# A change to a kernel

A Trainium2 kernel in Tile. Each change is traced through the code before it is run; then its result is given, and at the end why.

## The kernel

This version passes the check below.

~~~python
import math
from contextlib import ExitStack
from itertools import chain
import numpy as np
import concourse.bass as bass
import concourse.tile as tile
from concourse import mybir
from concourse.bass import ds
from concourse.masks import make_identity
from concourse._compat import with_exitstack
F32 = mybir.dt.float32
BF = mybir.dt.bfloat16
FR = mybir.dt.float32r
I32 = mybir.dt.int32
U8 = mybir.dt.uint8
AF = mybir.ActivationFunctionType
ALU = mybir.AluOpType
PSUM = bass.MemoryType.PSUM
DRAM = bass.MemoryType.DRAM
P = 128
S = 512
D = 512
KC = D // P
H = 16
HD = 32
A = 128
NE0 = 16
NE2 = 8
FF = 2048
NF = FF // P
MASKED = -1.0e30
ORDER = mybir.DependencyInfo(mybir.DependencyClass.NoSync, mybir.DependencyReason.DATA)
JW = P + 2
EV = 4
LAG = 2
BEHIND = 2
AHEAD = 3
BACKS = {1: (0,), 2: (1,), 3: (2,), 5: (3,), 6: (4,)}
LO1, LO2 = "vv", "gg"
def run(main, *others):
    for n, _ in enumerate(main):
        for start, every, g in others:
            if n >= start and (n - start) % every == 0:
                next(g, None)
    for _, _, g in others:
        for _ in g:
            pass
class K:
    def __init__(self, tc, ins, outs, nb):
        self.tc, self.nc, self.i, self.o, self.nb = tc, tc.nc, ins, outs, nb
    def split(self, hi, lo, src, hi_eng="v", lo_eng="v"):
        nc = self.nc
        if hi_eng == "v":
            nc.vector.tensor_copy(hi, src)
        else:
            nc.scalar.activation(hi, src, AF.Copy)
        eng = nc.vector if lo_eng == "v" else nc.gpsimd
        return eng.tensor_tensor(lo, src, hi.bitcast(F32), ALU.subtract)
    def mm3(self, ps, terms, start=True, stop=True):
        n = len(terms)
        for t, (lh, ll, rh, rl) in enumerate(terms):
            mm = self.nc.tensor.matmul
            mm(ps, lh, rh, start=start and t == 0, stop=False)
            mm(ps, lh, rl, start=False, stop=False)
            mm(ps, ll, rh, start=False, stop=stop and t == n - 1)
    def setup(self, cp):
        nc, tc, i, nb = self.nc, self.tc, self.i, self.nb
        self.ident = cp.tile([P, P], F32, name="ident")
        make_identity(nc, self.ident)
        self.mhalf = cp.tile([P, KC], F32, name="mhalf")
        nc.gpsimd.memset(self.mhalf, -0.5)
        self.cols = cp.tile([P, i["cols"].shape[1]], F32, name="cols")
        nc.sync.dma_start(self.cols, i["cols"])
        c = self.cols
        self.c_downb, self.c_bada = c[:, 0:1], c[:, 1:9]
        self.c_bq, self.c_bk, self.c_bv, self.c_bo = c[:, 9:13], c[:, 13:17], c[:, 17:21], c[:, 21:25]
        self.c_b1, self.c_b2, self.c_g2, self.c_beta2 = c[:, 25:41], c[:, 41:45], c[:, 45:49], c[:, 49:53]
        ti = cp.tile([P, 3, nb], I32, name="ti")
        for n, k in enumerate(("tok0", "tok1", "tok2")):
            nc.sync.dma_start(ti[:, n, :], i[k].unsqueeze(0).to_broadcast([P, nb]))
        tf = cp.tile([P, 3, nb], F32, name="tf")
        nc.vector.tensor_copy(tf, ti)
        w = cp.tile([P, 4, nb], F32, name="tw")
        self.valid = cp.tile([P, nb], F32, name="valid")
        self.invalid = cp.tile([P, nb], F32, name="invalid")
        nc.vector.tensor_scalar(w[:, 0, :], tf[:, 0, :], 0.0, None, ALU.is_ge)
        nc.vector.tensor_scalar(w[:, 1, :], tf[:, 0, :], float(NE0), None, ALU.is_lt)
        nc.vector.tensor_tensor(self.valid, w[:, 0, :], w[:, 1, :], ALU.mult)
        nc.vector.tensor_scalar(self.invalid, self.valid, -1.0, 1.0, ALU.mult, ALU.add)
        self.idx = cp.tile([P, 2, nb], I32, name="idx")
        nc.vector.tensor_scalar(w[:, 2, :], tf[:, 0, :], 0.0, float(NE0 - 1), ALU.max, ALU.min)
        nc.vector.tensor_copy(self.idx[:, 0, :], w[:, 2, :])
        nc.vector.tensor_scalar(w[:, 3, :], tf[:, 2, :], 0.0, float(NE2), ALU.is_lt, ALU.mult)
        nc.vector.tensor_tensor(w[:, 3, :], w[:, 3, :], tf[:, 2, :], ALU.add)
        nc.vector.tensor_scalar(w[:, 3, :], w[:, 3, :], 0.0, float(NE2 - 1), ALU.max, ALU.min)
        nc.vector.tensor_copy(self.idx[:, 1, :], w[:, 3, :])
        dt = cp.tile([P, nb], F32, name="dt")
        nc.sync.dma_start(dt, i["dt"].unsqueeze(0).to_broadcast([P, nb]))
        self.b1s = cp.tile([P, NF], F32, name="b1s")
        nc.vector.tensor_scalar(self.b1s, self.c_b1, 0.851, None, ALU.mult)
        self.hdt = cp.tile([P, nb], F32, name="hdt")
        nc.vector.tensor_scalar(self.hdt, dt, 0.5, None, ALU.mult)
        self.tf = tf
        self.ada = cp.tile([P, 8, nb], F32, name="ada")
    def embed(self, sp, pp):
        nc, i, nb = self.nc, self.i, self.nb
        t = self.tf[:, 1, :]
        wada = []
        for n in range(2):
            w = sp.tile([P, KC, D], F32, tag="wst", bufs=2, name=f"wada{n}")
            nc.sync.dma_start(w, i["w_ada"][:, n * D : (n + 1) * D].rearrange("(c p) n -> p c n", p=P))
            wada.append(w)
        freq = sp.tile([P, 2], F32, name="freq")
        nc.sync.dma_start(freq, i["freq"])
        q = sp.tile([P, 4, nb], F32, name="q")
        qh = sp.tile([P, nb], FR, name="qh")
        v = nc.vector
        v.tensor_scalar(q[:, 0, :], t, 0.01, None, ALU.mult)
        v.tensor_copy(qh, q[:, 0, :])
        v.tensor_tensor(q[:, 1, :], q[:, 0, :], qh.bitcast(F32), ALU.subtract)
        v.scalar_tensor_tensor(q[:, 2, :], qh.bitcast(F32), -100.0, t, ALU.mult, ALU.add)
        v.scalar_tensor_tensor(q[:, 2, :], q[:, 1, :], -100.0, q[:, 2, :], ALU.mult, ALU.add)
        v.scalar_tensor_tensor(q[:, 3, :], q[:, 2, :], 0.01, q[:, 0, :], ALU.mult, ALU.add)
        v.tensor_scalar(q[:, 3, :], q[:, 3, :], 4000.0, None, ALU.mult)
        e = sp.tile([P, KC, nb], F32, name="e")
        k = sp.tile([P, KC, nb], F32, name="k")
        r = sp.tile([P, KC, nb], F32, name="r")
        for cc in range(KC):
            v.tensor_scalar(e[:, cc, :], q[:, 3, :], freq[:, cc % 2 : cc % 2 + 1], None, ALU.mult)
        big = 12582912.0
        for hf, quarter in ((0, 0.0), (1, 0.25)):
            sl = slice(2 * hf, 2 * hf + 2)
            v.tensor_scalar(k[:, sl, :], e[:, sl, :], float(np.float32(1.0 / (2.0 * math.pi))), quarter, ALU.mult, ALU.add)
        v.tensor_scalar(k, k, big, None, ALU.add)
        v.tensor_scalar(k, k, big, None, ALU.subtract)
        p1 = 6.28125
        p2 = float(np.float32(math.floor((2.0 * math.pi - p1) * 2.0**22) / 2.0**22))
        p3 = float(np.float32(2.0 * math.pi - p1 - p2))
        v.scalar_tensor_tensor(r, k, -p1, e, ALU.mult, ALU.add)
        v.scalar_tensor_tensor(r, k, -p2, r, ALU.mult, ALU.add)
        v.scalar_tensor_tensor(r, k, -p3, r, ALU.mult, ALU.add)
        v.tensor_scalar(r[:, 2:4, :], r[:, 2:4, :], math.pi / 2.0, None, ALU.add)
        pi = float(np.nextafter(np.float32(math.pi), np.float32(0)))
        v.tensor_scalar(r, r, -pi, pi, ALU.max, ALU.min)
        em = sp.tile([P, KC, nb], F32, name="em")
        nc.scalar.activation(em, r, AF.Sin)
        nc.scalar.activation(em, em, AF.Silu)
        for m in range(8):
            ps = pp.tile([P, nb], F32, tag="ps", bufs=6, name=f"ada{m}")
            for kc in range(KC):
                nc.tensor.matmul(ps, wada[m // 4][:, kc, m % 4 * P : (m % 4 + 1) * P], em[:, kc, :], start=kc == 0, stop=kc == KC - 1)
            v.tensor_scalar(self.ada[:, m, :], ps, self.c_bada[:, m : m + 1], None, ALU.add)
        v.tensor_scalar(self.ada[:, 0:4, :], self.ada[:, 0:4, :], 1.0, None, ALU.add)
    def setup_grids(self):
        nc, i = self.nc, self.i
        g, sp = nc.gpsimd, self.sp
        self.grid = []
        for jc in range(4):
            t = []
            for n, tag in enumerate(("u", "ym", "yp", "vp", "vm")):
                t.append(sp.tile([P, 4, JW], F32, tag=tag, bufs=1, name=f"gin{jc}_{n}"))
                nc.sync.dma_start(t[n], i["grids"][jc][:, n])
            b2, b0, a0, b1, a1 = t
            o = sp.tile([P, 6, 4, JW], F32, tag="gr", bufs=1, name=f"gout{jc}")
            g.tensor_scalar(o[:, 0], b2, 0.5, 0.0, ALU.mult, ALU.add)
            g.tensor_tensor(o[:, 1], b0, a0, ALU.subtract)
            g.tensor_tensor(o[:, 2], b0, a0, ALU.add)
            g.tensor_tensor(o[:, 3], b1, a1, ALU.subtract)
            g.tensor_tensor(o[:, 4], b1, a1, ALU.add)
            g.tensor_tensor(o[:, 5], b0, b1, ALU.add)
            g.tensor_scalar(o[:, 5], o[:, 5], -2.0, 0.0, ALU.mult, ALU.add)
            d = self.dp.tile([P, 6, 4, JW], F32, name=f"grid{jc}")
            nc.sync.dma_start(d, o)
            self.grid.append(d)
            yield
    def rstd(self, pool, mv, eps, name):
        nc = self.nc
        n = mv.shape[1]
        ve = pool.tile([P, n], F32, tag="ve", name=f"ve_{name}")
        nc.vector.tensor_scalar(ve, mv[:, :, 1], eps, None, ALU.add)
        rs = pool.tile([P, n], F32, tag="rs", name=f"rs_{name}")
        nc.gpsimd.tensor_tensor(rs, ve, self.mhalf[:, 0:n], ALU.pow)
        return rs
    def phase_a1(self, kp):
        nc, tc, i, nb, dp = self.nc, self.tc, self.i, self.nb, self.dp
        v, s, g, pe, sy = nc.vector, nc.scalar, nc.gpsimd, nc.tensor, nc.sync
        self.x1_d, self.qk_d, self.v_d = [], [], []
        with ExitStack() as es:
            sp = es.enter_context(tc.tile_pool(name="a1", bufs=1))
            pp = es.enter_context(tc.tile_pool(name="a1ps", bufs=1, space=PSUM))
            def weight(wp, name, src, shape, scale=None):
                st = sp.tile([P, 4, D], F32, tag="wst", bufs=2, name=f"st_{name}")
                view = st if len(shape) == 3 and shape[1] == 4 and shape[2] == D else None
                if view is None:
                    n = shape[1] * (shape[2] if len(shape) == 3 else 1)
                    view = st.rearrange("p a b -> p (a b)")[:, 0:n]
                    if len(shape) == 3:
                        view = view.rearrange("p (a b) -> p a b", a=shape[1])
                sy.dma_start(view, src)
                if scale is not None:
                    v.tensor_scalar(view, view, scale, None, ALU.mult)
                hi = wp.tile(shape, FR, name=f"{name}h")
                lo = wp.tile(shape, FR, name=f"{name}l")
                self.split(hi, lo, view, "s", "v")
                return hi, lo
            dnh, dnl = weight(sp, "dn", i["downT"].rearrange("(c p) a -> p c a", p=P), [P, KC, A])
            uph, upl = weight(sp, "up", i["upT"], [P, D])
            qs = 1.0 / math.sqrt(HD)
            wsrc = lambda n: i[n].rearrange("(c p) n -> p c n", p=P)
            upb = sp.tile([P, D], F32, name="upb")
            sy.dma_start(upb, i["upb"].unsqueeze(0).to_broadcast([P, D]))
            gb = sp.tile([P, D], F32, name="gb")
            sy.dma_start(gb, i["ln0g"].unsqueeze(0).to_broadcast([P, D]))
            bb = sp.tile([P, D], F32, name="bb")
            sy.dma_start(bb, i["ln0b"].unsqueeze(0).to_broadcast([P, D]))
            bqs = kp.tile([P, KC], F32, name="bqs")
            v.tensor_scalar(bqs, self.c_bq, qs, None, ALU.mult)
            W = {}
            def front(b):
                xT = sp.tile([P, KC, S], F32, tag="xT", bufs=1, name=f"xT{b}")
                sy.dma_start(xT, i["xT"][b].rearrange("(c p) t -> p c t", p=P))
                xh = sp.tile([P, KC, S], FR, tag="xh", bufs=1, name=f"xh{b}")
                xl = sp.tile([P, KC, S], FR, tag="xl", bufs=1, name=f"xl{b}")
                for kc in range(KC):
                    self.split(xh[:, kc, :], xl[:, kc, :], xT[:, kc, :], "s", "v" if kc % 2 else "g")
                we = sp.tile([P, A], F32, tag="we", bufs=2, name=f"we{b}")
                ec = sp.tile([P, 2], F32, tag="ec", bufs=2, name=f"ec{b}")
                r = sy.value_load(self.idx[0:1, 0, b : b + 1], min_val=0, max_val=NE0 - 1)
                sy.dma_start(we, i["exW"][ds(r, 1)].rearrange("e p n -> p (e n)"))
                sy.dma_start(ec, i["exb"][ds(r, 1)].rearrange("e p n -> p (e n)"))
                t0 = sp.tile([P, A], F32, tag="wi", bufs=1, name=f"wi{b}")
                v.tensor_scalar(t0, self.ident, self.invalid[:, b : b + 1], None, ALU.mult)
                v.scalar_tensor_tensor(we, we, self.valid[:, b : b + 1], t0, ALU.mult, ALU.add)
                eb = sp.tile([P, 1], F32, tag="eb", bufs=2, name=f"eb{b}")
                v.scalar_tensor_tensor(eb, ec[:, 0:1], self.valid[:, b : b + 1], ec[:, 1:2], ALU.mult, ALU.add)
                weh = sp.tile([P, A], FR, tag="weh", bufs=2, name=f"weh{b}")
                wel = sp.tile([P, A], FR, tag="wel", bufs=2, name=f"wel{b}")
                self.split(weh, wel, we)
                ps = pp.tile([P, S], F32, tag="ps", bufs=6, name=f"dn{b}")
                self.mm3(ps, [(dnh[:, kc], dnl[:, kc], xh[:, kc], xl[:, kc]) for kc in range(KC)])
                h = sp.tile([P, S], F32, tag="h", bufs=2, name=f"h{b}")
                s.activation(h, ps, AF.Gelu, bias=self.c_downb)
                hh = sp.tile([P, S], FR, tag="hh", bufs=2, name=f"hh{b}")
                hl = sp.tile([P, S], FR, tag="hl", bufs=2, name=f"hl{b}")
                self.split(hh, hl, h)
                ps = pp.tile([P, S], F32, tag="ps", bufs=6, name=f"ex{b}")
                self.mm3(ps, [(weh, wel, hh, hl)])
                eh = sp.tile([P, S], FR, tag="hh", bufs=2, name=f"eh{b}")
                el = sp.tile([P, S], FR, tag="hl", bufs=2, name=f"el{b}")
                s.activation(eh, ps, AF.Identity, bias=eb)
                v.scalar_tensor_tensor(el, ps, eb, eh.bitcast(F32), ALU.add, ALU.subtract)
                xn = sp.tile([P, 4, D], F32, tag="xn", bufs=2, name=f"xn{b}")
                sy.dma_start(xn, i["x"][b].rearrange("(t p) d -> p t d", p=P))
                st = sp.tile([P, 4, 6], F32, tag="st", bufs=2, name=f"st{b}")
                mv = sp.tile([P, 4, 2], F32, tag="mv", bufs=2, name=f"mv{b}")
                for t in range(4):
                    g.tensor_tensor(xn[:, t, :], xn[:, t, :], upb, ALU.add)
                    ps = pp.tile([P, S], F32, tag="ps", bufs=6, name=f"up{b}_{t}")
                    tk = slice(t * P, (t + 1) * P)
                    self.mm3(ps, [(eh[:, tk], el[:, tk], uph, upl)])
                    v.tensor_tensor(xn[:, t, :], ps, xn[:, t, :], ALU.add)
                    v.bn_stats(st[:, t, :], xn[:, t, :])
                    v.bn_aggr(mv[:, t, :], st[:, t, :])
                rs = self.rstd(sp, mv, 1e-5, f"a{b}")
                st1 = sp.tile([P, 4, 6], F32, tag="st", bufs=2, name=f"st1{b}")
                mv1 = sp.tile([P, 4, 2], F32, tag="mv", bufs=2, name=f"mv1{b}")
                for t in range(4):
                    z = xn[:, t, :]
                    v.scalar_tensor_tensor(z, z, mv[:, t, 0:1], gb, ALU.subtract, ALU.mult)
                    v.scalar_tensor_tensor(z, z, rs[:, t : t + 1], bb, ALU.mult, ALU.add)
                    v.bn_stats(st1[:, t, :], z)
                    v.bn_aggr(mv1[:, t, :], st1[:, t, :])
                if b == 0:
                    self.embed(sp, pp)
                rs1 = self.rstd(sp, mv1, 1e-5, f"b{b}")
                nm1 = sp.tile([P, 4], F32, tag="nm1", bufs=2, name=f"nm1{b}")
                v.scalar_tensor_tensor(nm1, mv1[:, :, 0], -1.0, rs1, ALU.mult, ALU.mult)
                for t in range(4):
                    z = xn[:, t, :]
                    g.tensor_scalar(z, z, rs1[:, t : t + 1], nm1[:, t : t + 1], ALU.mult, ALU.add)
                x1h = kp.tile([P, KC, S], FR, tag="x1h", bufs=AHEAD, name=f"x1h{b}")
                x1l = kp.tile([P, KC, S], FR, tag="x1l", bufs=AHEAD, name=f"x1l{b}")
                x1_d = dp.tile([P, KC, S], F32, name=f"x1_d{b}")
                for dc in range(KC):
                    pt = pp.tile([P, S], F32, tag="tr", bufs=2, name=f"tr{b}_{dc}")
                    for t in range(4):
                        pe.transpose(pt[:, t * P : (t + 1) * P], xn[:, t, dc * P : (dc + 1) * P], self.ident)
                    x1 = sp.tile([P, S], F32, tag="x1", bufs=2, name=f"x1{b}_{dc}")
                    s.activation(x1, pt, AF.Identity, bias=self.ada[:, 4 + dc, b : b + 1], scale=self.ada[:, dc, b : b + 1])
                    self.split(x1h[:, dc, :], x1l[:, dc, :], x1)
                    sy.dma_start(x1_d[:, dc, :], x1)
                self.x1_d.append(x1_d)
                made[b] = x1h, x1l
            self.bqs, self.W, made = bqs, {}, {}
            for b in range(nb):
                front(b)
                if b == 0:
                    for n in "qkv":
                        self.W[n] = weight(kp, f"w{n}", i[f"w{n}"].rearrange("(c p) n -> p c n", p=P), [P, KC, D], qs if n == "q" else None)
                for c in BACKS.get(b, ()):
                    bank = lambda name: pp.tile([P, S], F32, tag="ps", bufs=6, name=name)
                    run(self.back(c, made.pop(c), kp, bank))
            return made
    def back(self, b, x1, kp, bank):
        nc, dp = self.nc, self.dp
        v, s, sy = nc.vector, nc.scalar, nc.sync
        x1h, x1l = x1
        qk_d = dp.tile([H, 3, HD, 2, S], F32, name=f"qk_d{b}")
        for n, (w, bias) in enumerate((("q", self.bqs), ("k", self.c_bk))):
            wh, wl = self.W[w]
            for m in range(KC):
                cs = slice(m * P, (m + 1) * P)
                ps = bank(f"{w}{b}_{m}")
                for kc in range(KC):
                    self.mm3(ps, [(wh[:, kc, cs], wl[:, kc, cs], x1h[:, kc], x1l[:, kc])], kc == 0, kc == KC - 1)
                    yield
                ph = kp.tile([P, S], FR, tag="ph", bufs=2, name=f"{w}h{b}_{m}")
                pl = kp.tile([P, S], FR, tag="pl", bufs=2, name=f"{w}l{b}_{m}")
                s.activation(ph, ps, AF.Identity, bias=bias[:, m : m + 1])
                v.scalar_tensor_tensor(pl, ps, bias[:, m : m + 1], ph.bitcast(F32), ALU.add, ALU.subtract)
                for j, part in enumerate((ph, ph, pl) if n == 0 else (ph, pl, ph)):
                    sy.dma_start(qk_d[4 * m : 4 * m + 4, j, :, n], part.bitcast(F32))
        self.qk_d.append(qk_d)
        v_d = dp.tile([P, 4, D], F32, name=f"v_d{b}")
        wh, wl = self.W["v"]
        for t in range(4):
            tk = slice(t * P, (t + 1) * P)
            ps = bank(f"v{b}_{t}")
            for kc in range(KC):
                self.mm3(ps, [(x1h[:, kc, tk], x1l[:, kc, tk], wh[:, kc], wl[:, kc])], kc == 0, kc == KC - 1)
                yield
            vt = kp.tile([P, D], F32, tag="vt", bufs=2, name=f"vt{b}_{t}")
            s.activation(vt, ps, AF.Copy)
            sy.dma_start(v_d[:, t, :], vt)
        self.v_d.append(v_d)
    def launch(self):
        nb, tc = self.nb, self.tc
        self.n_ev = self.n_bank = self.n_side = self.n_pair = 0
        self.acc = self.last_func = None
        none = iter(())
        manual = lambda es: es.enter_context(tc.manual_schedule(engines={mybir.EngineType.PE}))
        with ExitStack() as es:
            with ExitStack() as before:
                kp = before.enter_context(tc.tile_pool(name="kp", bufs=1, side="right"))
                x1 = self.phase_a1(kp)
                self.ap = es.enter_context(tc.tile_pool(name="at", bufs=1, reuse_waits="tile"))
                self.pp = es.enter_context(tc.tile_pool(name="mps", bufs=1, space=PSUM, reuse_waits="tile"))
                manual(es)
                backs = chain.from_iterable(self.back(b, x1[b], kp, self.side_bank) for b in sorted(x1))
                run(backs, (0, 1, self.attention(0)))
            self.sp = es.enter_context(tc.tile_pool(name="m", bufs=1, side="right", reuse_waits="tile"))
            run(self.project(0))
            run(self.enter1(0))
            leave = none
            for b in range(nb):
                more = b + 1 < nb
                run(
                    self.layer1(b),
                    (0, 1, self.attention(b + 1) if more else none),
                    (12, 8, leave),
                    (16, 24, none if b else self.setup_grids()),
                )
                self.leave1(b)
                run(self.project(b + 1) if more else none)
                run(
                    self.layer2(b),
                    (8, 6, self.enter1(b + 1) if more else none),
                    (16, 8, self.layer3(b - 1) if b else none),
                )
                leave = self.leave2(b)
                next(leave)
            run(leave)
            run(self.layer3(nb - 1))
    def side_bank(self, name):
        self.n_side += 1
        return self.pp.tile([P, S], F32, tag=f"acc{self.n_side % 2}", bufs=1, name=name)
    def bank(self, shape, name):
        self.n_bank += 1
        n = self.n_bank % 6
        tag = "s" if self.acc is not None or n < 3 else ("acc2", "acc3", "h")[n - 3]
        return self.pp.tile(shape, F32, tag=tag, bufs=3 if tag == "s" else 1, name=name)
    def op_pair(self, name):
        self.n_pair += 1
        pool = self.ap if self.n_pair % 2 else self.sp
        return [pool.tile([P, KC, S], FR, tag=f"x{t}", bufs=1, name=f"{name}{t}") for t in "hl"]
    def attention(self, b):
        after = self.last_func
        nc, i, sp, pp = self.nc, self.i, self.ap, self.pp
        v, s, g, pe, sy = nc.vector, nc.scalar, nc.gpsimd, nc.tensor, nc.sync
        mk = sp.tile([P, 4, S], U8, tag="mk", bufs=1, name=f"mk{b}")
        sy.dma_start(mk, i["mask"][b].rearrange("(c p) k -> p c k", p=P))
        mn = sp.tile([P, 4, S], BF, tag="mn", bufs=1, name=f"mn{b}")
        g.tensor_scalar(mn, mk, MASKED, 0.0, ALU.mult, ALU.add)
        ch, cl = self.ctx = self.op_pair(f"ctx{b}")
        tiles = [(m, hf, h, c) for m in range(KC) for hf in range(2) for h in range(4) for c in range(2)]
        vts, qks, group = {}, {}, {}
        def scores(m, hf, h, c):
            nonlocal after, fs
            if (hf, h, c) == (0, 0, 0):
                vt = vts[m] = sp.tile([P, 4, P], F32, tag="vt", bufs=2, name=f"vt{b}_{m}")
                sy.dma_start(vt, self.v_d[b][:, :, m * P : (m + 1) * P])
            if (hf, c) == (0, 0):
                t = qks[m, h] = sp.tile([96, 2, S], FR, tag="qk", bufs=5, name=f"qk{b}_{m}_{h}")
                sy.dma_start(t.bitcast(F32), self.qk_d[b][4 * m + h].rearrange("j d n t -> (j d) n t"))
            if (h, c) == (0, 0):
                group[m, hf] = (
                    sp.tile([P, 4, 2], F32, tag="nmx", bufs=2, name=f"nmx{b}_{m}_{hf}"),
                    sp.tile([P, 2, 4], F32, tag="sm", bufs=3, name=f"sm{b}_{m}_{hf}"),
                    [],
                )
            nmx, sm, pts = group[m, hf]
            if c == 0:
                pts.append(sp.tile([P, 4, 256], F32, tag="pT", bufs=6, name=f"pT{b}_{m}_{hf}_{h}"))
                fs = sp.tile([P, 2, S], F32, tag="fs", bufs=2, name=f"fs{b}_{m}_{h}_{hf}")
                fsrc = i["fside"][b, 4 * m + h, hf * 256 : (hf + 1) * 256]
                sy.dma_start(fs, fsrc.rearrange("(c p) k -> p c k", p=P))
            qc = 2 * hf + c
            nm = f"{b}_{m}_{h}_{qc}"
            t = qks[m, h]
            g.tensor_tensor(fs[:, c, :], fs[:, c, :], mn[:, qc, :], ALU.add)
            ps = self.bank([P, S], f"sc{nm}")
            pe.matmul(ps, t[:, 0, qc * P : (qc + 1) * P], t[:, 1, :], start=True, stop=True)
            sb = sp.tile([P, S], F32, tag="sb", bufs=2, name=f"sb{nm}")
            v.tensor_tensor_reduce(sb, ps, fs[:, c, :], -1.0, 3.0e38, ALU.add, ALU.min, nmx[:, h, c : c + 1])
            pr = sp.tile([P, S], F32, tag="pr", bufs=BEHIND + 1, name=f"pr{nm}")
            ex = s.activation(pr, sb, AF.Exp, bias=nmx[:, h, c : c + 1], scale=-1.0, accum_out=sm[:, c, h : h + 1])
            if after is not None:
                self.tc.add_manual_dep(ex.ins, after.ins.name, ORDER, reason="one table after the other")
                after = None
            return pr
        def transposed(pr, m, hf, h, c):
            pt = self.bank([P, 4, P], f"pt{b}_{m}_{hf}_{h}_{c}")
            for kc in range(4):
                pe.transpose(pt[:, kc, :], pr[:, kc * P : (kc + 1) * P], self.ident)
            dst = group[m, hf][2][h][:, :, c * P : (c + 1) * P]
            if self.n_ev % EV == EV - 1:
                v.tensor_copy(dst, pt)
            else:
                s.activation(dst, pt, AF.Copy)
            self.n_ev += 1
        def weighted(m, hf):
            nm = f"{b}_{m}_{hf}"
            _, sm, pts = group.pop((m, hf))
            av = self.bank([P, 256], f"av{nm}")
            for kc in range(4):
                for h in range(4):
                    hs = slice(h * HD, (h + 1) * HD)
                    pe.matmul(av[hs, :], vts[m][:, kc, hs], pts[h][:, kc, :], start=kc == 0, stop=kc == 3)
            ri = sp.tile([P, 2, 4], F32, tag="ri", bufs=2, name=f"ri{nm}")
            v.reciprocal(ri, sm)
            rb = sp.tile([P, 2, 4, HD], F32, tag="rb", bufs=1, name=f"rb{nm}")
            v.tensor_copy(rb, ri.unsqueeze(3).to_broadcast([P, 2, 4, HD]))
            pR = self.bank([P, 2, P], f"pR{nm}")
            for c in range(2):
                pe.transpose(pR[:, c, :], rb[:, c].rearrange("p h d -> p (h d)"), self.ident)
            R = sp.tile([P, 256], F32, tag="R", bufs=1, name=f"R{nm}")
            s.activation(R, pR.rearrange("p c q -> p (c q)"), AF.Copy)
            ct = sp.tile([P, 256], F32, tag="ct", bufs=1, name=f"ct{nm}")
            v.tensor_tensor(ct, av, R, ALU.mult)
            qs = slice(hf * 256, (hf + 1) * 256)
            bv = self.c_bv[:, m : m + 1]
            s.activation(ch[:, m, qs], ct, AF.Identity, bias=bv)
            v.scalar_tensor_tensor(cl[:, m, qs], ct, bv, ch[:, m, qs].bitcast(F32), ALU.add, ALU.subtract)
        fs, waiting = None, []
        for n, tl in enumerate(tiles):
            waiting.append((scores(*tl), *tl))
            yield
            if len(waiting) > BEHIND:
                transposed(*waiting.pop(0))
            if n % 8 == 3 and n > 8:
                weighted(*tiles[n - 8][:2])
            yield
        for tl in waiting:
            transposed(*tl)
            yield
        weighted(*tiles[-1][:2])
        yield
    def stream(self, name, src, lo="gg"):
        sp = self.sp
        out = []
        for k in range(2):
            wt = sp.tile([P, 512], F32, tag=f"wt{k}", bufs=2, name=f"wt{name}_{k}")
            self.nc.sync.dma_start(wt, src[:, 512 * k : 512 * (k + 1)])
            wh = sp.tile([P, 512], FR, tag=f"wh{k}", bufs=2, name=f"wh{name}_{k}")
            wl = sp.tile([P, 512], FR, tag=f"wl{k}", bufs=2, name=f"wl{name}_{k}")
            self.split(wh, wl, wt, "s", lo[k])
            out.append((wh, wl))
        return out
    def norm(self, b, src, cols, eps):
        nc, sp, pp = self.nc, self.sp, self.pp
        zt = sp.tile([P, 4, D], F32, tag="zt", bufs=2, name=f"zt{b}_{eps}")
        st = sp.tile([P, 4, 6], F32, tag="st", bufs=2, name=f"st{b}_{eps}")
        mv = sp.tile([P, 4, 2], F32, tag="mv", bufs=2, name=f"mv{b}_{eps}")
        for t in range(4):
            pt = self.bank([P, S], f"nt{b}_{eps}_{t}")
            for dc in range(KC):
                nc.tensor.transpose(pt[:, dc * P : (dc + 1) * P], src[:, dc, cols(t)], self.ident)
            nc.scalar.activation(zt[:, t, :], pt, AF.Copy)
            nc.vector.bn_stats(st[:, t, :], zt[:, t, :])
            nc.vector.bn_aggr(mv[:, t, :], st[:, t, :])
            yield
        return zt, mv, self.rstd(sp, mv, eps, f"m{b}_{eps}")
    def project(self, b):
        nc, sp, pp = self.nc, self.sp, self.pp
        v, sy = nc.vector, nc.sync
        ch, cl = self.ctx
        x2 = sp.tile([P, KC, S], F32, tag="x2", bufs=1, name=f"x2_{b}")
        for dc in range(KC):
            if dc % 2 == 0:
                w = self.stream(f"o{b}_{dc}", self.i["wo"][dc // 2])
            wh, wl = w[dc % 2]
            x1 = sp.tile([P, S], F32, tag="ht", bufs=2, name=f"x1r{b}_{dc}")
            sy.dma_start(x1, self.x1_d[b][:, dc, :])
            ps = self.bank([P, S], f"wo{b}_{dc}")
            self.mm3(ps, [(wh[:, kc * P : (kc + 1) * P], wl[:, kc * P : (kc + 1) * P], ch[:, kc], cl[:, kc]) for kc in range(KC)])
            v.scalar_tensor_tensor(x2[:, dc, :], ps, self.c_bo[:, dc : dc + 1], x1, ALU.add, ALU.add)
            yield
        self.x2 = x2
    def enter1(self, b):
        nc, sp, pp, x2 = self.nc, self.sp, self.pp, self.x2
        v, s, pe = nc.vector, nc.scalar, nc.tensor
        zt, mv, rs = yield from self.norm(b, x2, lambda t: slice(t * P, (t + 1) * P), 1e-5)
        for _ in range(LAG):
            yield
        hh, hl = self.op_pair(f"h{b}")
        for t in range(4):
            z = zt[:, t, :]
            v.tensor_scalar(z, z, mv[:, t, 0:1], rs[:, t : t + 1], ALU.subtract, ALU.mult)
        for dc in range(KC):
            pt = self.bank([P, S], f"hT{b}_{dc}")
            for t in range(4):
                pe.transpose(pt[:, t * P : (t + 1) * P], zt[:, t, dc * P : (dc + 1) * P], self.ident)
            ht = sp.tile([P, S], F32, tag="ht", bufs=2, name=f"ht{b}_{dc}")
            s.activation(ht, pt, AF.Identity, bias=self.c_beta2[:, dc : dc + 1], scale=self.c_g2[:, dc : dc + 1])
            self.split(hh[:, dc, :], hl[:, dc, :], ht)
            yield
        self.entered = x2, hh, hl
    def ffn(self, nm, xh, xl, wsrc, bcols, func):
        nc, sp, pp = self.nc, self.sp, self.pp
        acc = self.acc = [pp.tile([P, S], F32, tag=f"acc{dc}", bufs=1, name=f"acc{nm}_{dc}") for dc in range(KC)]
        def second(f, w, gh, gl):
            wh, wl = w
            for dc in range(KC):
                cs = slice(dc * P, (dc + 1) * P)
                self.mm3(acc[dc], [(wh[:, cs], wl[:, cs], gh, gl)], f == 0, f == NF - 1)
                yield
        late = None
        for f in range(NF):
            (wh, wl), w2 = self.stream(f"{nm}_{f}", wsrc(f), LO1 if func is None else LO2)
            ps = pp.tile([P, S], F32, tag="h", bufs=1, name=f"h{nm}_{f}")
            for kc in range(KC):
                cs = slice(kc * P, (kc + 1) * P)
                self.mm3(ps, [(wh[:, cs], wl[:, cs], xh[:, kc], xl[:, kc])], kc == 0, kc == KC - 1)
                if kc < KC - 1:
                    yield
            gt = sp.tile([P, S], F32, tag="gt", bufs=1, name=f"g{nm}_{f}")
            bias = bcols[:, f : f + 1]
            if func is None:
                at = nc.scalar.activation(gt, ps, AF.Tanh, bias=self.b1s[:, f : f + 1], scale=0.851)
                nc.gpsimd.tensor_scalar(gt, gt, 0.5, 0.5, ALU.mult, ALU.add)
                nc.vector.scalar_tensor_tensor(gt, ps, bias, gt, ALU.add, ALU.mult)
            else:
                at = nc.scalar.activation(gt, ps, func, bias=bias)
            gh = sp.tile([P, S], FR, tag="gh", bufs=2, name=f"gh{nm}_{f}")
            gl = sp.tile([P, S], FR, tag="gl", bufs=2, name=f"gl{nm}_{f}")
            self.behind = self.split(gh, gl, gt)
            yield
            if late is not None:
                yield from second(*late)
            late = (f, w2, gh, gl)
        self.last_func = at
        yield from second(*late)
    def layer1(self, b):
        self.res, hh, hl = self.entered
        return self.ffn(f"1_{b}", hh, hl, lambda f: self.i["wf1"][f], self.c_b1, None)
    def leave1(self, b):
        sp, v = self.sp, self.nc.vector
        acc, x2 = self.acc, self.res
        xh, xl = self.op_pair(f"x3{b}")
        for dc in range(KC):
            x3 = sp.tile([P, S], F32, tag="ht", bufs=2, name=f"x3_{b}_{dc}")
            v.scalar_tensor_tensor(x3, acc[dc], self.c_b2[:, dc : dc + 1], x2[:, dc, :], ALU.add, ALU.add)
            self.split(xh[:, dc, :], xl[:, dc, :], x3)
        self.x3 = xh, xl
    def layer2(self, b):
        i, sp, sy = self.i, self.sp, self.nc.sync
        xh, xl = self.x3
        r = sy.value_load(self.idx[0:1, 1, b : b + 1], min_val=0, max_val=NE2 - 1)
        ec = sp.tile([P, NF + KC], F32, tag="ec", bufs=2, name=f"ec_{b}")
        sy.dma_start(ec, i["e2c"][ds(r, 1)].rearrange("e p n -> p (e n)"))
        self.e2 = r, ec
        return self.ffn(f"2_{b}", xh, xl, lambda f: i["wf2"][ds(r, 1), f].rearrange("e p n -> p (e n)"), ec, AF.Gelu)
    def leave2(self, b):
        nc, i, sp = self.nc, self.i, self.sp
        v, sy = nc.vector, nc.sync
        acc, (xh, xl), (r, ec) = self.acc, self.x3, self.e2
        rT = sp.tile([P, KC, S], F32, tag="zt", bufs=2, name=f"rT{b}")
        for dc in range(KC):
            bo = ec[:, NF + dc : NF + dc + 1]
            v.scalar_tensor_tensor(rT[:, dc, :], acc[dc], bo, xh[:, dc, :].bitcast(F32), ALU.add, ALU.add)
        for dc in range(KC):
            v.tensor_tensor(rT[:, dc, :], rT[:, dc, :], xl[:, dc, :].bitcast(F32), ALU.add)
        yield
        f, mv, rs = yield from self.norm(b, rT, lambda t: slice(t, None, 4), 1e-12)
        gb = []
        for n in range(2):
            t = sp.tile([P, D], F32, tag="ht", bufs=2, name=f"gb{b}_{n}")
            sy.dma_start(t, i["e2g"][ds(r, 1), n].to_broadcast([P, D]))
            gb.append(t)
        for t in range(4):
            z = f[:, t, :]
            v.scalar_tensor_tensor(z, z, mv[:, t, 0:1], gb[0], ALU.subtract, ALU.mult)
        for t in range(4):
            z = f[:, t, :]
            v.scalar_tensor_tensor(z, z, rs[:, t : t + 1], gb[1], ALU.mult, ALU.add)
        self.f = f
    def beyond(self, dst, Z, Y, sign, sl, shape, name):
        v = self.nc.vector
        w = [self.sp.tile(shape, F32, tag=f"by{n}", bufs=1, name=f"by{n}{name}") for n in range(2)]
        w, u = (x[sl] for x in w)
        tt, stt = v.tensor_tensor, v.scalar_tensor_tensor
        tt(w, Z(0), Y(0), ALU.add)
        tt(w, w, Z(2), ALU.add)
        tt(w, w, Y(2), ALU.add)
        stt(w, w, 4.0, Z(3), ALU.mult, ALU.subtract)
        tt(w, w, Y(3), ALU.subtract)
        stt(w, Z(1), -6.0, w, ALU.mult, ALU.add)
        stt(w, Y(1), -6.0, w, ALU.mult, ALU.add)
        tt(u, Z(0), Y(0), ALU.subtract)
        tt(u, u, Z(1), ALU.subtract)
        tt(u, u, Y(1), ALU.add)
        stt(u, u, 3.0, Z(2), ALU.mult, ALU.add)
        tt(u, u, Y(2), ALU.subtract)
        stt(w, u, float(sign), w, ALU.mult, ALU.add)
        v.tensor_scalar(dst, w, 0.5, None, ALU.mult)
    def layer3(self, b):
        nc, sp, f = self.nc, self.sp, self.f
        v, g, sy = nc.vector, nc.gpsimd, nc.sync
        tile_ = lambda shape, tag, jc, bufs=1: sp.tile(shape, F32, tag=tag, bufs=bufs, name=f"{tag}{b}_{jc}")
        for jc in range(4):
            c0 = jc * P
            gr = tile_([P, 6, 4, JW], "gr", jc)
            sy.dma_start(gr, self.grid[jc])
            l0, l1 = (1 if jc == 0 else 0), (JW - 1 if jc == 3 else JW)
            fw = f[:, :, c0 - 1 + l0 : c0 - 1 + l1]
            fo = f[:, :, c0 : c0 + P]
            own = slice(1, JW - 1)
            u = tile_([P, 4, JW], "u", jc)
            at = v.tensor_tensor(u[:, :, l0:l1], gr[:, 0, :, l0:l1], fw, ALU.mult)
            self.tc.add_manual_dep(at.ins, self.behind.ins.name, ORDER, reason="fills the second layer's time")
            for edge, o in ((0, 1), (JW - 1, -1)):
                if (edge == 0 and jc == 0) or (edge and jc == 3):
                    x = lambda k: u[:, :, edge + k * o : edge + k * o + 1]
                    v.tensor_tensor(x(0), x(1), x(2), ALU.subtract)
                    v.scalar_tensor_tensor(x(0), x(0), 3.0, x(3), ALU.mult, ALU.add)
            dd = tile_([P, 4, P], "dd", jc)
            v.tensor_tensor(dd, u[:, :, 2:JW], u[:, :, 0:P], ALU.subtract)
            vp = tile_([P, 5, P], "vp", jc)
            vm = tile_([P, 5, P], "vm", jc)
            v.tensor_tensor(vp[:, 0:4], gr[:, 1, :, own], fo, ALU.mult)
            v.tensor_tensor(vp[:, 0:4], vp[:, 0:4], dd, ALU.add)
            v.tensor_tensor(vm[:, 1:5], gr[:, 2, :, own], fo, ALU.mult)
            v.tensor_tensor(vm[:, 1:5], vm[:, 1:5], dd, ALU.subtract)
            yield
            s0, s1 = slice(0, 1), slice(96, 128)
            self.beyond(vm[s0, 0, :], lambda k: vm[s0, k + 1, :], lambda k: vp[s0, k, :], 1, s0, [P, P], f"t{b}_{jc}")
            lg = tile_([P, P], "lg", jc)
            self.beyond(lg[s1, :], lambda k: vm[s1, 4 - k, :], lambda k: vp[s1, 3 - k, :], -1, s1, [P, P], f"l{b}_{jc}")
            sy.dma_start(vm[1:P, 0, :], vm[0 : P - 1, 4, :])
            sy.dma_start(vp[0 : P - 1, 4, :], vp[1:P, 0, :])
            sy.dma_start(vp[P - 1 : P, 4, :], lg[P - 1 : P, :])
            yield
            ym = tile_([P, 4, JW], "ym", jc)
            yp = tile_([P, 4, JW], "yp", jc)
            v.tensor_tensor(ym[:, :, 1:l1], gr[:, 3, :, 1:l1], f[:, :, c0 : c0 - 1 + l1], ALU.mult)
            v.tensor_tensor(yp[:, :, l0 : JW - 1], gr[:, 4, :, l0 : JW - 1], f[:, :, c0 - 1 + l0 : c0 + P], ALU.mult)
            al = (slice(None),)
            if jc == 0:
                c = lambda x: (lambda k: x[:, :, 1 + k])
                self.beyond(yp[:, :, 0], c(yp), c(ym), 1, al, [P, 4], f"f{b}")
            if jc == 3:
                c = lambda x: (lambda k: x[:, :, JW - 2 - k])
                self.beyond(ym[:, :, JW - 1], c(yp), c(ym), -1, al, [P, 4], f"r{b}")
            a = tile_([P, 4, P], "a", jc, 2)
            g.tensor_tensor(a, gr[:, 5, :, own], fo, ALU.mult)
            g.tensor_tensor(a, a, vp[:, 1:5], ALU.add)
            g.tensor_tensor(a, a, vm[:, 0:4], ALU.add)
            v.tensor_tensor(dd, ym[:, :, 2:JW], yp[:, :, 0:P], ALU.add)
            v.tensor_tensor(a, a, dd, ALU.add)
            v.scalar_tensor_tensor(a, a, self.hdt[:, b : b + 1], fo, ALU.mult, ALU.add)
            v.tensor_scalar(a, a, 0.0, None, ALU.max)
            sy.dma_start(self.o["out"][b].rearrange("(p i) d -> p i d", i=4)[:, :, c0 : c0 + P], a)
            yield
@with_exitstack
def tile_kernel(ctx: ExitStack, tc: tile.TileContext, ins, outs, nb):
    k = K(tc, ins, outs, nb)
    cp = ctx.enter_context(tc.tile_pool(name="const", bufs=1))
    k.dp = ctx.enter_context(tc.tile_pool(name="dram", bufs=1, space=DRAM))
    k.setup(cp)
    k.launch()
    return k
def _layout(n):
    c = np.ascontiguousarray
    col = lambda a: a.reshape(-1, P).T
    j = lambda *a: np.concatenate(a, axis=-1)
    w = lambda w1, w2: j(
        w1.reshape(w1.shape[:-2] + (KC, P, NF, P)).swapaxes(-4, -2).reshape(w1.shape[:-2] + (NF, P, KC * P)),
        w2.reshape(w2.shape[:-2] + (NF, P, D)),
    )
    half = D // 2
    freq = np.exp(np.arange(half, dtype=np.float32) * np.float32(-math.log(10000.0) / (half - 1))).astype(np.float32)
    e2 = lambda a: a.reshape(NE2, -1, P).swapaxes(1, 2)
    g = {k: np.asarray(a) for k, a in n.items()}
    L0 = lambda k: g["L0_cond_" + k]
    L1 = lambda k: g["L1_cond_" + k]
    L2 = lambda k: g["L2_cond_" + k]
    ag, bg = g["L3_cond_A_grid"], g["L3_cond_B_grid"]
    at = np.clip(np.arange(4)[:, None] * P - 1 + np.arange(JW)[None], 0, S - 1)
    grids = np.stack([bg[2], bg[0], ag[0], bg[1], ag[1]])[:, :, at].reshape(5, P, 4, 4, JW).transpose(3, 1, 0, 2, 4)
    out = {
        "x": g["x"],
        "xT": g["x"].swapaxes(1, 2),
        "tok0": g["itok_B_0_15"],
        "tok1": g["itok_B_34_63"],
        "tok2": g["itok_B_0_7"],
        "dt": g["condB_dt"],
        "fside": g["fside_Bx16xSxS_0"],
        "mask": g["mask_Bx1xSxS_bk0"][:, 0],
        "downT": L0("down_W").T,
        "upT": L0("up_W").T,
        "upb": L0("up_b"),
        "exW": L0("expert_W").swapaxes(1, 2),
        "exb": np.stack([L0("expert_b"), L0("domain_emb")], axis=-1),
        "ln0g": L0("ln_gamma"),
        "ln0b": L0("ln_beta"),
        "w_ada": L1("W_ada"),
        "wq": L1("Wq"),
        "wk": L1("Wk"),
        "wv": L1("Wv"),
        "wo": L1("Wo").reshape(KC, P, 2, 2, P).transpose(2, 1, 3, 0, 4).reshape(2, P, 1024),
        "wf1": w(L1("W1"), L1("W2")),
        "wf2": w(L2("Wi"), L2("Wo")),
        "e2c": j(e2(L2("bi")), e2(L2("bo"))),
        "e2g": np.stack([L2("gamma"), L2("beta")], axis=1),
        "cols": j(
            col(L0("down_b")), col(L1("b_ada")), col(L1("bq")), col(L1("bk")), col(L1("bv")), col(L1("bo")),
            col(L1("b1")), col(L1("b2")), col(L1("g2")), col(L1("beta2")),
        ),
        "freq": freq.reshape(2, P).T,
        "grids": grids,
    }
    return {k: c(a) for k, a in out.items()}
def kernel(**inputs):
    import concourse.bacc as bacc
    from concourse.bass_utils import run_bass_kernel_spmd as run
    nc = bacc.Bacc("TRN2", target_bir_lowering=False, num_devices=1)
    arrays = {f"in_{k}": a for k, a in _layout(inputs).items()}
    ins = {
        k[3:]: nc.dram_tensor(k, a.shape, mybir.dt.from_np(a.dtype), kind="ExternalInput").ap() for k, a in arrays.items()
    }
    shape = inputs["x"].shape
    outs = {"out": nc.dram_tensor("out", shape, F32, kind="ExternalOutput").ap()}
    with tile.TileContext(nc, schedule_with_timeline_sim=True) as tc:
        tile_kernel(tc, ins, outs, shape[0])
    r = run(nc, [arrays], core_ids=[0])
    return r.results[0]["out"]
~~~

## The check

Each version is built for the chip and then run in the instruction-level simulator with its race detector on. The run must end, and the outputs must be finite and agree with the reference within bounds. A version can fail by a data race, a semaphore race, a deadlock, NaN or inf, wrong values, a read of memory that it has not written, or a refusal by the build. The simulator fills memory that was never written with NaN and refuses most reads of bytes that still belong to an earlier tile. Tile gives a tile its slot at its first write; tiles of one tag take their slots in the order in which the code first writes them, while other ready work may be reordered; a deadlock over slots is found when the kernel is built.

## Change 1, to the kernel above

~~~diff
--- before.py
+++ after.py
@@ -35,7 +35,7 @@
 LAG = 2
 BEHIND = 2
 AHEAD = 3
-BACKS = {1: (0,), 2: (1,), 3: (2,), 5: (3,), 6: (4,)}
+STEPS = [0, 0, 49, 48, 48, 48, 48, 32]
 LO1, LO2 = "vv", "gg"
 def run(main, *others):
     for n, _ in enumerate(main):
@@ -146,7 +146,7 @@
         nc.scalar.activation(em, r, AF.Sin)
         nc.scalar.activation(em, em, AF.Silu)
         for m in range(8):
-            ps = pp.tile([P, nb], F32, tag="ps", bufs=6, name=f"ada{m}")
+            ps = pp.tile([P, nb], F32, tag="ps", bufs=3, name=f"ada{m}")
             for kc in range(KC):
                 nc.tensor.matmul(ps, wada[m // 4][:, kc, m % 4 * P : (m % 4 + 1) * P], em[:, kc, :], start=kc == 0, stop=kc == KC - 1)
             v.tensor_scalar(self.ada[:, m, :], ps, self.c_bada[:, m : m + 1], None, ALU.add)
@@ -155,9 +155,10 @@
         nc, i = self.nc, self.i
         g, sp = nc.gpsimd, self.sp
         self.grid = []
+        self.edge_d = [[[self.dp.tile([1, 8 * P], F32, name=f"edge{n}{jc}{e}") for e in range(2)] for jc in range(4)] for n in range(2)]
         for jc in range(4):
             t = []
-            for n, tag in enumerate(("u", "ym", "yp", "vp", "vm")):
+            for n, tag in enumerate(("u", "ym", "yp", "vv", "lg")):
                 t.append(sp.tile([P, 4, JW], F32, tag=tag, bufs=1, name=f"gin{jc}_{n}"))
                 nc.sync.dma_start(t[n], i["grids"][jc][:, n])
             b2, b0, a0, b1, a1 = t
@@ -206,7 +207,6 @@
             dnh, dnl = weight(sp, "dn", i["downT"].rearrange("(c p) a -> p c a", p=P), [P, KC, A])
             uph, upl = weight(sp, "up", i["upT"], [P, D])
             qs = 1.0 / math.sqrt(HD)
-            wsrc = lambda n: i[n].rearrange("(c p) n -> p c n", p=P)
             upb = sp.tile([P, D], F32, name="upb")
             sy.dma_start(upb, i["upb"].unsqueeze(0).to_broadcast([P, D]))
             gb = sp.tile([P, D], F32, name="gb")
@@ -236,14 +236,14 @@
                 weh = sp.tile([P, A], FR, tag="weh", bufs=2, name=f"weh{b}")
                 wel = sp.tile([P, A], FR, tag="wel", bufs=2, name=f"wel{b}")
                 self.split(weh, wel, we)
-                ps = pp.tile([P, S], F32, tag="ps", bufs=6, name=f"dn{b}")
+                ps = pp.tile([P, S], F32, tag="ps", bufs=3, name=f"dn{b}")
                 self.mm3(ps, [(dnh[:, kc], dnl[:, kc], xh[:, kc], xl[:, kc]) for kc in range(KC)])
                 h = sp.tile([P, S], F32, tag="h", bufs=2, name=f"h{b}")
                 s.activation(h, ps, AF.Gelu, bias=self.c_downb)
                 hh = sp.tile([P, S], FR, tag="hh", bufs=2, name=f"hh{b}")
                 hl = sp.tile([P, S], FR, tag="hl", bufs=2, name=f"hl{b}")
                 self.split(hh, hl, h)
-                ps = pp.tile([P, S], F32, tag="ps", bufs=6, name=f"ex{b}")
+                ps = pp.tile([P, S], F32, tag="ps", bufs=3, name=f"ex{b}")
                 self.mm3(ps, [(weh, wel, hh, hl)])
                 eh = sp.tile([P, S], FR, tag="hh", bufs=2, name=f"eh{b}")
                 el = sp.tile([P, S], FR, tag="hl", bufs=2, name=f"el{b}")
@@ -255,7 +255,7 @@
                 mv = sp.tile([P, 4, 2], F32, tag="mv", bufs=2, name=f"mv{b}")
                 for t in range(4):
                     g.tensor_tensor(xn[:, t, :], xn[:, t, :], upb, ALU.add)
-                    ps = pp.tile([P, S], F32, tag="ps", bufs=6, name=f"up{b}_{t}")
+                    ps = pp.tile([P, S], F32, tag="ps", bufs=3, name=f"up{b}_{t}")
                     tk = slice(t * P, (t + 1) * P)
                     self.mm3(ps, [(eh[:, tk], el[:, tk], uph, upl)])
                     v.tensor_tensor(xn[:, t, :], ps, xn[:, t, :], ALU.add)
@@ -292,15 +292,20 @@
                 self.x1_d.append(x1_d)
                 made[b] = x1h, x1l
             self.bqs, self.W, made = bqs, {}, {}
+            banks = [lambda name: pp.tile([P, S], F32, tag="kq", bufs=3, name=name)]
+            bank = lambda name: banks[-1](name)
+            backs = chain.from_iterable(self.back(b, made.pop(b), kp, bank) for b in range(nb))
             for b in range(nb):
-                front(b)
+                with tc.high_priority(1000):
+                    front(b)
                 if b == 0:
                     for n in "qkv":
-                        self.W[n] = weight(kp, f"w{n}", i[f"w{n}"].rearrange("(c p) n -> p c n", p=P), [P, KC, D], qs if n == "q" else None)
-                for c in BACKS.get(b, ()):
-                    bank = lambda name: pp.tile([P, S], F32, tag="ps", bufs=6, name=name)
-                    run(self.back(c, made.pop(c), kp, bank))
-            return made
+                        src = i[f"w{n}"].rearrange("(c p) n -> p c n", p=P)
+                        self.W[n] = weight(kp, f"w{n}", src, [P, KC, D], qs if n == "q" else None)
+                for _ in range(STEPS[b]):
+                    next(backs)
+            banks.append(self.side_bank)
+            return backs
     def back(self, b, x1, kp, bank):
         nc, dp = self.nc, self.dp
         v, s, sy = nc.vector, nc.scalar, nc.sync
@@ -310,10 +315,11 @@
             wh, wl = self.W[w]
             for m in range(KC):
                 cs = slice(m * P, (m + 1) * P)
-                ps = bank(f"{w}{b}_{m}")
                 for kc in range(KC):
+                    yield
+                    if kc == 0:
+                        ps = bank(f"{w}{b}_{m}")
                     self.mm3(ps, [(wh[:, kc, cs], wl[:, kc, cs], x1h[:, kc], x1l[:, kc])], kc == 0, kc == KC - 1)
-                    yield
                 ph = kp.tile([P, S], FR, tag="ph", bufs=2, name=f"{w}h{b}_{m}")
                 pl = kp.tile([P, S], FR, tag="pl", bufs=2, name=f"{w}l{b}_{m}")
                 s.activation(ph, ps, AF.Identity, bias=bias[:, m : m + 1])
@@ -325,10 +331,11 @@
         wh, wl = self.W["v"]
         for t in range(4):
             tk = slice(t * P, (t + 1) * P)
-            ps = bank(f"v{b}_{t}")
             for kc in range(KC):
+                yield
+                if kc == 0:
+                    ps = bank(f"v{b}_{t}")
                 self.mm3(ps, [(x1h[:, kc, tk], x1l[:, kc, tk], wh[:, kc], wl[:, kc])], kc == 0, kc == KC - 1)
-                yield
             vt = kp.tile([P, D], F32, tag="vt", bufs=2, name=f"vt{b}_{t}")
             s.activation(vt, ps, AF.Copy)
             sy.dma_start(v_d[:, t, :], vt)
@@ -342,11 +349,10 @@
         with ExitStack() as es:
             with ExitStack() as before:
                 kp = before.enter_context(tc.tile_pool(name="kp", bufs=1, side="right"))
-                x1 = self.phase_a1(kp)
+                backs = self.phase_a1(kp)
                 self.ap = es.enter_context(tc.tile_pool(name="at", bufs=1, reuse_waits="tile"))
                 self.pp = es.enter_context(tc.tile_pool(name="mps", bufs=1, space=PSUM, reuse_waits="tile"))
                 manual(es)
-                backs = chain.from_iterable(self.back(b, x1[b], kp, self.side_bank) for b in sorted(x1))
                 run(backs, (0, 1, self.attention(0)))
             self.sp = es.enter_context(tc.tile_pool(name="m", bufs=1, side="right", reuse_waits="tile"))
             run(self.project(0))
@@ -655,21 +661,26 @@
                     v.scalar_tensor_tensor(x(0), x(0), 3.0, x(3), ALU.mult, ALU.add)
             dd = tile_([P, 4, P], "dd", jc)
             v.tensor_tensor(dd, u[:, :, 2:JW], u[:, :, 0:P], ALU.subtract)
-            vp = tile_([P, 5, P], "vp", jc)
-            vm = tile_([P, 5, P], "vm", jc)
+            vv = tile_([P, 10, P], "vv", jc)
+            vm, vp = vv[:, 0:5], vv[:, 5:10]
             v.tensor_tensor(vp[:, 0:4], gr[:, 1, :, own], fo, ALU.mult)
             v.tensor_tensor(vp[:, 0:4], vp[:, 0:4], dd, ALU.add)
             v.tensor_tensor(vm[:, 1:5], gr[:, 2, :, own], fo, ALU.mult)
             v.tensor_tensor(vm[:, 1:5], vm[:, 1:5], dd, ALU.subtract)
             yield
-            s0, s1 = slice(0, 1), slice(96, 128)
-            self.beyond(vm[s0, 0, :], lambda k: vm[s0, k + 1, :], lambda k: vp[s0, k, :], 1, s0, [P, P], f"t{b}_{jc}")
-            lg = tile_([P, P], "lg", jc)
-            self.beyond(lg[s1, :], lambda k: vm[s1, 4 - k, :], lambda k: vp[s1, 3 - k, :], -1, s1, [P, P], f"l{b}_{jc}")
+            ed = tile_([16, 8, 16], "ed", jc, 2)
+            for e in range(2):
+                src = self.edge_d[b % 2][jc][e]
+                sy.dma_start(src, vv[e * (P - 1) : e * (P - 1) + 1, 1:9].rearrange("o r c -> o (r c)"))
+                src = src.rearrange("o (r w c) -> (o w) r c", c=16, r=8)
+                sy.dma_start(ed[8 * e : 8 * e + 8], src[:, ::-1] if e else src)
             sy.dma_start(vm[1:P, 0, :], vm[0 : P - 1, 4, :])
             sy.dma_start(vp[0 : P - 1, 4, :], vp[1:P, 0, :])
-            sy.dma_start(vp[P - 1 : P, 4, :], lg[P - 1 : P, :])
-            yield
+            yield
+            eo = tile_([16, 16], "eo", jc, 2)
+            self.beyond(eo, lambda k: ed[:, k], lambda k: ed[:, 4 + k], 1, slice(0, 16), [16, 16], f"e{b}_{jc}")
+            sy.dma_start(vm[0:1, 0, :].rearrange("o (w c) -> o w c", c=16), eo[0:8])
+            sy.dma_start(vp[P - 1 : P, 4, :].rearrange("o (w c) -> o w c", c=16), eo[8:16])
             ym = tile_([P, 4, JW], "ym", jc)
             yp = tile_([P, 4, JW], "yp", jc)
             v.tensor_tensor(ym[:, :, 1:l1], gr[:, 3, :, 1:l1], f[:, :, c0 : c0 - 1 + l1], ALU.mult)
~~~

### Trace

1. Hunks in order.
- `BACKS` becomes `STEPS`, the number of `next(backs)` calls after each `front(b)`.
- `embed`: PSUM tag "ps" goes from 6 slots to 3.
- `setup_grids`: 16 DRAM tiles `edge_d` of [1, 1024]; staging tags "vp", "vm" become "vv", "lg".
- Unused `wsrc` removed.
- `front`: three "ps" tiles go to `bufs=3`.
- `phase_a1`: PSUM tag "kq" with 3 slots, one chained generator `backs`, `high_priority(1000)` round `front`, `side_bank` appended at the end.
- `back`: `yield` moves before each `mm3`; `bank` is called at `kc == 0`.
- `launch`: the rest of `backs` runs beside `attention(0)`.
- `layer3`: `vm`, `vp` become halves of `vv`; the edge rows go through DRAM into `ed`; one `beyond` writes `eo`; two DMAs carry `eo` back.

2. PSUM in "a1ps". "ps" 3 + "tr" 2 + "kq" 3 = 8 banks, as 6 + 2 before. Each "ps" and "kq" tile is read out straight after its group stops, so three slots rotate without a cycle inside either tag.

3. Counting `STEPS`. One `back` has 2·4·4 + 4·4 = 48 yields, each before an `mm3`. The value of nb is not printed; `STEPS` has 8 entries and the old `BACKS` reached key 6, so nb = 8 is taken.
- After front 2: 49 calls. Calls 1 to 48 reach the yields of back 0; call 49 finishes it, pops `made[1]` and stops at the first yield of back 1.
- Fronts 3 to 6: 48 calls each, which finish backs 1 to 4 and pop `made[2]` to `made[5]`. Each popped entry was made by an earlier front.
- After front 7: 32 calls from yield 1 of back 5 end at yield 33, the first of the v part (t = 0, kc = 0), ahead of `bank(...)`.
No "kq" accumulation is open when "a1ps" closes. Later tiles come from `banks[-1]`, now `side_bank`, and `self.pp` exists by then. Back 0, which fills `qk_d[0]` and `v_d[0]` for `attention(0)`, was written in full after front 2.

4. Slots of "x1h" and "x1l", `bufs=AHEAD`, 3. Front 3 needs the slot of `x1h0`; back 0 stands before it in the code. Front 4 needs that of `x1h1`, whose back completes after front 3. Front 7 needs `x1h4`, finished after front 6. Backs use "kq", "ph", "pl", "vt", none held by a front. Can the raised priority starve a back? A front waiting for an x1 slot holds "tr" and "x1" tiles only, and the back it waits for needs neither. Tile finds such a cycle at build, and none appears here.

5. `high_priority(1000)` only reorders ready work. Its signature is not among the printed lines. The "wst" tag is first written in code order: dn, up, wada0, wada1, wq, wk, wv, unchanged.

6. `setup_grids` tags. The five staging tiles have five distinct tags with one slot each, all live together, so nothing waits on itself. "lg" grows from 512 to 2080 bytes per partition; "vv" is 5120, against 2560 + 2560 before. New are "ed" 2·512 and "eo" 2·64. Growth is about 2.7 KiB. `edge_d` is created on the first `next` of `setup_grids` during `layer1(0)`, ahead of `layer3(0)`, which first runs in `layer2(1)`.

7. Layout of `vv`. Rows 0 to 4 are `vm`, rows 5 to 9 are `vp`. Rows 1:9 are `vm[1:5]` then `vp[0:4]`, all written by the four vector operations before the first `yield`. The DMA into `src` reads 1024 contiguous elements of partition 0 or 127 and stays inside the row.

8. The way back. `src.rearrange("o (r w c) -> (o w) r c", c=16, r=8)` gives w = 8: partition w, row r holds columns 16w to 16w+15. This rearranges the DRAM side only.
- e = 0: `ed[:, k]` is `vv` row 1+k = `vm[k + 1]`, and `ed[:, 4 + k]` is row 5+k = `vp[k]`. These are the old Z and Y with sign 1.
- e = 1, reversed: `ed[:, k]` is row 8−k = `vp[3 - k]`, the old Y; `ed[:, 4 + k]` is row 4−k = `vm[4 - k]`, the old Z.
Does the swap match the old sign −1? The terms of `w` are symmetric in Z and Y. `u` = 3(Z0 − Y0 − Z1 + Y1) + Z2 − Y2 changes sign under the swap. Sign +1 on swapped operands therefore equals sign −1 on the originals. Only rounding order differs.

9. Legality of that load. The destination `ed[8:16]` starts at partition 8, written by a DMA. `src[:, ::-1]` has a negative step on a middle dimension of a DRAM pattern, with 64-byte contiguous runs. The Trainium skill does not say whether a DMA takes such a step; the addresses stay within the 1024 elements. This is left as a small risk of refusal.

10. `beyond` on `ed`. All operands cover partitions 0 to 15, one quadrant. Both halves of `ed` are written before the reads. The "by" tiles of [16, 16] and [P, 4] share tags sized to the larger, and each is written before it is read.

11. The write-back DMAs. The destination `vm[0:1, 0, :]` viewed as [1, 8, 16] is 128 contiguous elements of one partition; the source `eo[0:8]` is [8, 16], its partitions taken from dim 0, as the Trainium skill, "DMA: Bandwidth & Descriptors", requires. The element order agrees: partition w, column c lands at 16w + c. The two shapes differ in rank but both hold 128 elements. The passing kernel already has `sy.dma_start(qk_d[4 * m : 4 * m + 4, j, :, n], part.bitcast(F32))`, [4, 32, 512] against [128, 512], which shows that unequal shapes build, though with a DRAM destination; the builder's check for this case is not printed.

12. Ordering. `vm[1:P, 0]` and `vm[0:1, 0]` cover row 0 on disjoint partitions; `vp[0 : P - 1, 4]` and `vp[P - 1 : P, 4]` cover row 9. The reads `vp[:, 1:5]` and `vm[:, 0:4]` follow all four in code. `edge_d[b % 2][jc][e]` is written, read, and rewritten two batches later. The same skill page says a shared queue does not order two DMAs; the order comes from Tile's access history on the pool tile `self.dp.tile(...)`. The next `vv`, one slot, waits for every accessor of the previous one. Each `layer3` generator is drained by `run` before the next starts, and the yield count stays at three per jc.

13. Weighing. The step counts land on a group boundary, the slots rotate, PSUM stays at 8 banks and the swapped edge formula is exact. What remains is a possible refusal: the reversed DRAM pattern, the unequal SBUF shapes, or 2.7 KiB more in pool "m". None is shown by a printed line. The riskiest new access is the DMA reading `edge_d` after its write, ordered because it is a pool tile from `self.dp.tile([1, 8 * P], ...)`. The forecast is a pass.

Verdict before the run: it passes the check (chance of passing: 72 in 100).

### Result

The version passed the check.

## Why change 1 passed

A near version read memory that it had not written, or went out of bounds:

~~~text
RuntimeError: Attempt to read data for sbuf tensor vv0_0_10037 (id: 1823) accessed memory that's potentially conflicting with
  - wvh_395 (line 203, id: 75)
  - gin3_3_6264 (line 162, id: 1055)
~~~

From that version to this one:

~~~diff
--- before.py
+++ after.py
@@ -156,5 +156,5 @@
         g, sp = nc.gpsimd, self.sp
         self.grid = []
-        self.edge_d = [[[self.dp.tile([1, 10 * P], F32, name=f"edge{n}{jc}{e}") for e in range(2)] for jc in range(4)] for n in range(2)]
+        self.edge_d = [[[self.dp.tile([1, 8 * P], F32, name=f"edge{n}{jc}{e}") for e in range(2)] for jc in range(4)] for n in range(2)]
         for jc in range(4):
             t = []
@@ -662,6 +662,6 @@
             dd = tile_([P, 4, P], "dd", jc)
             v.tensor_tensor(dd, u[:, :, 2:JW], u[:, :, 0:P], ALU.subtract)
-            vv = tile_([P, 2, 5, P], "vv", jc)
-            vm, vp = vv[:, 0], vv[:, 1]
+            vv = tile_([P, 10, P], "vv", jc)
+            vm, vp = vv[:, 0:5], vv[:, 5:10]
             v.tensor_tensor(vp[:, 0:4], gr[:, 1, :, own], fo, ALU.mult)
             v.tensor_tensor(vp[:, 0:4], vp[:, 0:4], dd, ALU.add)
@@ -672,7 +672,7 @@
             for e in range(2):
                 src = self.edge_d[b % 2][jc][e]
-                sy.dma_start(src, vv[e * (P - 1) : e * (P - 1) + 1].rearrange("o n r c -> o (n r c)"))
-                src = src.rearrange("o (r w c) -> (o w) r c", c=16, r=10)
-                sy.dma_start(ed[8 * e : 8 * e + 8], src[:, 8:0:-1] if e else src[:, 1:9])
+                sy.dma_start(src, vv[e * (P - 1) : e * (P - 1) + 1, 1:9].rearrange("o r c -> o (r c)"))
+                src = src.rearrange("o (r w c) -> (o w) r c", c=16, r=8)
+                sy.dma_start(ed[8 * e : 8 * e + 8], src[:, ::-1] if e else src)
             sy.dma_start(vm[1:P, 0, :], vm[0 : P - 1, 4, :])
             sy.dma_start(vp[0 : P - 1, 4, :], vp[1:P, 0, :])
~~~

The most exposed new access is the DMA that copies an edge partition of `vv` to `edge_d`. At that point the four vector operations have written `vm[1:5]` and `vp[0:4]`, rows 1 to 8 of `vv`. Rows 0 and 9 are first written later, by `sy.dma_start(vm[1:P, 0, :], ...)`, `sy.dma_start(vp[0 : P - 1, 4, :], ...)` and the two copies from `eo`.

The passing version reads `vv[e * (P - 1) : e * (P - 1) + 1, 1:9]`: 8 rows, 1024 elements, all written. The near version read all ten rows, `"o n r c -> o (n r c)"`, and cut them down only on the DRAM side with `src[:, 1:9]`. Rows 0 and 9 then still held earlier tiles' bytes, and the message refuses the read of `vv0_0_10037` as conflicting with `gin3_3_6264`, the staging tile of tag "vv", and with `wvh_395`. The message names no instruction; by the code, this DMA is the only read of `vv` that touches rows not yet written, and the diff changes no other read. The rule is the simulator's: for a DMA like this one, a tile's bytes are readable only after that tile wrote them, even if the values are dropped later.

The edge values stay right because swapping Z and Y flips the sign of `u`. The chip was not run.

The trace in hindsight. The forecast was right. Step 7 decided it: rows 1:9 are all written before the first `yield`, the point on which the near version failed. Step 13 ranked the DRAM write-then-read as riskiest instead. Step 6 is false in "Growth is about 2.7 KiB": "vp" and "vm" vanish (−5120), "vv" adds 5120, "ed" 1024, "eo" 128, and "lg" grows 1568, giving 2720 bytes, but the step leaves out the two "by" tags, which shrink from 512 to 64 bytes each (−896) because no [P, P] tile uses them any more. The growth is 1824 bytes, about 1.8 KiB, and step 13 repeats the wrong figure. Step 4 is false in "holds "tr" and "x1" tiles only": such a front also holds `xn`, which its remaining transposes read; the back does not need that tile either, so the conclusion stands. Step 3 guessed nb = 8; steps 5, 9 and 11 rested on unprinted builder behaviour. The result settles that the reversed DRAM step, the unequal shapes and the space build and simulate, not how the chip behaves.

To carry over. When separate tiles are merged and a DMA copies part of the merged tile, list which rows are written before that DMA and check that its source pattern covers only those. Slicing after the copy does not excuse reading unwritten rows.
